# A change to a kernel

A Trainium2 kernel in Tile for eight cores. Each change is traced through the code before it is run; then its result is given, and at the end why.

## The inputs

From the reference program:

~~~python
kernel_name = 'mk_flamingo_gated_d1_seqx_r4_93889f'
~~~

The reference program's inputs, by name, type and shape, before any split over the cores:

~~~text
x: bfloat16 [32, 112, 256]
ctx_512: bfloat16 [32, 375, 128]
g_xattn: bfloat16 [1]
g_ffn: bfloat16 [1]
L0_xattn_Wq: bfloat16 [256, 1024]
L0_xattn_Wk: bfloat16 [128, 1024]
L0_xattn_Wv: bfloat16 [128, 1024]
L0_xattn_Wo: bfloat16 [1024, 256]
L0_xattn_bo: bfloat16 [256]
L0_ffn_router_w: bfloat16 [256, 14]
L0_ffn_rms_w: bfloat16 [14, 256]
L0_ffn_w1: bfloat16 [14, 256, 512]
L0_ffn_w2: bfloat16 [14, 512, 256]
L0_ffn_rms_w_s: bfloat16 [2, 256]
L0_ffn_w1_s: bfloat16 [2, 256, 512]
L0_ffn_w2_s: bfloat16 [2, 512, 256]
~~~

## The kernel

This version passes the check below.

~~~python
import concourse.tile as tile
import concourse.bass as bass
from concourse import mybir
from concourse.masks import make_identity
BF = mybir.dt.bfloat16
F32 = mybir.dt.float32
I32 = mybir.dt.int32
AF = mybir.ActivationFunctionType
ALU = mybir.AluOpType
AX = mybir.AxisListType
ET = mybir.EngineType
PSUM = bass.MemoryType.PSUM
NB, NT, D = 4, 112, 256
NTOK = NB * NT
NM, KV = 375, 128
MC = 125
NH, HD = 16, 64
NE, NR, HID = 16, 14, 512
CAP = 128
NBLK = -(-NTOK // CAP)
SL = 2 * NTOK
BLK = 128
NK = SL // BLK
LN_EPS, RMS_EPS, GATE_EPS = 1e-5, 1.1920929e-07, 1e-9
AXES = ("core_a", "core_b", "hbm")
def input_shard_spec():
    return {"x": (AXES, None, None), "ctx_512": (AXES, None, None)}
def kernel(tc, ins, outs):
    nc = tc.nc
    V, A, G, T, SP = nc.vector, nc.scalar, nc.gpsimd, nc.tensor, nc.sync
    out = outs[0]
    with tc.tile_pool(name="const", bufs=1) as cp, tc.tile_pool(name="work", bufs=2) as wp, \
            tc.tile_pool(name="pj", bufs=2, space=PSUM) as pj, \
            tc.manual_schedule(engines={ET.PE, ET.DVE, ET.Activation, ET.Pool}):
        apc = tc.tile_pool(name="att", bufs=1)
        ap = apc.__enter__()
        xt = cp.tile([NT, NB, D], BF, name="xt")
        ct = ap.tile([MC, NB, 3, KV], BF, name="ct")
        wk = ap.tile([128, 1024], BF, name="wk")
        wv = ap.tile([128, 1024], BF, name="wv")
        wq = ap.tile([128, 2, 1024], BF, name="wq")
        gx = cp.tile([128, 2], BF, name="gx")
        bo = cp.tile([128, D], BF, name="bo")
        rtw = cp.tile([128, 2, NR], BF, name="rtw")
        rws = cp.tile([NE, D], BF, name="rws")
        wo = cp.tile([128, 8, D], BF, name="wo")
        w1 = cp.tile([128, NE, 2, HID], BF, name="w1")
        w2 = cp.tile([128, NE, 4, D], BF, name="w2")
        cx = ins["ctx_512"][:, :, :].rearrange("b (p c) d -> p b c d", c=3)
        A.dma_start(out=xt[:], in_=ins["x"][:, :, :].rearrange("b n d -> n b d"))
        SP.dma_start(out=wk[:], in_=ins["L0_xattn_Wk"][:, :])
        A.dma_start(out=ct[:, 0:2], in_=cx[:, 0:2])
        SP.dma_start(out=wv[:], in_=ins["L0_xattn_Wv"][:, :])
        A.dma_start(out=ct[:, 2:4], in_=cx[:, 2:4])
        SP.dma_start(out=wq[:], in_=ins["L0_xattn_Wq"][:, :].rearrange("(k p) f -> p k f", p=128))
        SP.dma_start(out=gx[:, 0:1], in_=ins["g_xattn"][:].rearrange("(a b) -> a b", a=1).to_broadcast([128, 1]))
        SP.dma_start(out=gx[:, 1:2], in_=ins["g_ffn"][:].rearrange("(a b) -> a b", a=1).to_broadcast([128, 1]))
        SP.dma_start(out=bo[:], in_=ins["L0_xattn_bo"][:].rearrange("(a b) -> a b", a=1).to_broadcast([128, D]))
        SP.dma_start(out=rtw[:], in_=ins["L0_ffn_router_w"][:, :].rearrange("(k p) e -> p k e", p=128))
        SP.dma_start(out=rws[0:NR], in_=ins["L0_ffn_rms_w"][:, :])
        SP.dma_start(out=rws[NR:NE], in_=ins["L0_ffn_rms_w_s"][:, :])
        SP.dma_start(out=wo[:], in_=ins["L0_xattn_Wo"][:, :].rearrange("(k p) f -> p k f", p=128))
        for e in [14, 15] + list(range(NR)):
            s1 = ins["L0_ffn_w1"][e] if e < NR else ins["L0_ffn_w1_s"][e - NR]
            s2 = ins["L0_ffn_w2"][e] if e < NR else ins["L0_ffn_w2_s"][e - NR]
            SP.dma_start(out=w1[:, e], in_=s1.rearrange("(k p) f -> p k f", p=128))
            SP.dma_start(out=w2[:, e], in_=s2.rearrange("(k p) f -> p k f", p=128))
        cold = ap.tile([128, 128], BF, name="cold")
        V.memset(cold[:], 0.0)
        ident = cp.tile([128, 128], BF, name="ident")
        make_identity(nc, ident[:])
        A.preload_act_table_set("natural_log_exp_and_others")
        ones = cp.tile([128, 128], BF, name="ones")
        G.memset(ones[:], 1.0)
        mhalf = cp.tile([128, NB], F32, name="mhalf")
        G.memset(mhalf[:], -0.5)
        tg = cp.tile([128, 2], F32, name="tg")
        rwf = cp.tile([128, 2, NE], F32, name="rwf")
        load = {"A": 0.0, "V": 0.0}
        def evac(out_, in_, n):
            ca, cv = 0.05 + n * 0.833e-3, 0.07 + n * 1.04e-3
            if load["A"] + ca <= load["V"] + cv:
                load["A"] += ca
                A.copy(out_, in_)
            else:
                load["V"] += cv
                V.tensor_copy(out_, in_)
        xT = ap.tile([128, 2, NTOK], BF, name="xT")
        cT = ap.tile([128, NB * NM], BF, name="cT")
        QT = ap.tile([128, 8, NTOK], BF, name="QT")
        wkT = ap.tile([128, 8, 128], BF, name="wkT")
        QK = ap.tile([128, 2, 8, NTOK], BF, name="QK")
        VT = [ap.tile([MC, 3, NH * HD], BF, name="VT%d" % b) for b in range(NB)]
        xb = cp.tile([NT, NB, D], F32, name="xb")
        x1 = cp.tile([NT, NB, D], F32, name="x1")
        xr = cp.tile([NT, NB, D], BF, name="xr")
        xrT = cp.tile([128, 2, NTOK], BF, name="xrT")
        inv2 = cp.tile([NT, NB], F32, name="inv2")
        oh = cp.tile([NT, NB, 2, NR], BF, name="oh")
        gt = cp.tile([NT, NB, 2, NR], BF, name="gt")
        mask = cp.tile([NT, NB, NR], BF, name="mask")
        gsum = cp.tile([NT, NR], BF, name="gsum")
        gate = cp.tile([NT, NB, 2], F32, name="gate")
        lg = cp.tile([NT, NB, NR], F32, name="lg")
        ex = cp.tile([NT, NB, NR], F32, name="ex")
        m8 = cp.tile([NT, NB, 8], F32, name="m8")
        pos = cp.tile([NT, NB, 2], F32, name="pos")
        off = cp.tile([1, 16], F32, name="off")
        offi = cp.tile([1, 16], I32, name="offi")
        P = cp.tile([NT, NB, SL], BF, name="P")
        PG = cp.tile([NT, NB, SL], BF, name="PG")
        hsh = cp.tile([128, 2, 4, NTOK], BF, name="hsh")
        hs = {e: hsh[:, e - 14] for e in (14, 15)}
        key = cp.tile([1, 2, 32], F32, name="key")
        mvx = cp.tile([NT, NB, 2], F32, name="mvx")
        rsx = cp.tile([NT, NB], F32, name="rsx")
        mv2 = cp.tile([NT, NB, 2], F32, name="mv2")
        big = cp.tile([128, 4 * NT], F32, name="big")
        ok = cp.tile([128, 1], BF, name="ok")
        ci = cp.tile([1, 4], I32, name="ci")
        cw = cp.tile([1, 4], F32, name="cw")
        cf = cp.tile([1, 16], F32, name="cf")
        over = cp.tile([1, NBLK, NR], F32, name="over")
        step = cp.tile([1, NBLK, NR], F32, name="step")
        OT, hj = [None] * NB, []
        def mm(out_, lhsT, rhs, start, stop):
            m = lhsT.shape[-1]
            for r in (slice(0, 64), slice(64, m)):
                T.matmul(out_[r], lhsT[:, r], rhs, start=start, stop=stop, skip_group_check=True)
        def pjt(shape, dt, name):
            return pj.tile(shape, dt, name=name, tag="pj")
        with tc.tile_pool(name="p1", bufs=6, space=PSUM) as p1:
            def p1t(shape, dt, name):
                return p1.tile(shape, dt, name=name, tag="p1")
            def ctx_t(b, eng):
                pt = p1t([128, 3, 128], BF, "ptc")
                for c in range(3):
                    T.transpose(pt[:, c, 0:MC], ct[:, b, c, :], ident[:MC, :MC])
                o = cT[:, b * NM:(b + 1) * NM].rearrange("p (c m) -> p c m", c=3)
                if eng is A:
                    A.copy(o, pt[:, :, 0:MC])
                else:
                    V.tensor_copy(o, pt[:, :, 0:MC])
            def proj_q(j):
                pq = p1t([128, 512], F32, "pq")
                for k in range(2):
                    T.matmul(pq[:, 0:NTOK], wq[:, k, j * 128:(j + 1) * 128], xT[:, k, :], start=(k == 0), stop=(k == 1))
                evac(QT[:, j, :], pq[:, 0:NTOK], NTOK)
            def wk_t(i):
                pt = p1t([128, 4, 128], BF, "ptk")
                for j in range(4):
                    T.transpose(pt[:, j, :], wk[:, (i * 4 + j) * 128:(i * 4 + j + 1) * 128], ident[:])
                evac(wkT[:, i * 4:(i + 1) * 4, :], pt[:], 512)
            def proj_qk(j):
                pq = [p1t([128, 512], F32, "pqk") for o in range(2)]
                for o in range(2):
                    r = slice(o * 64, o * 64 + 64)
                    T.matmul(pq[o][:, 0:NTOK], wkT[r, j, :], QT[r, j, :], start=True, stop=True)
                for o in range(2):
                    evac(QK[:, o, j, :], pq[o][:, 0:NTOK], NTOK)
            def proj_v(b, c, g, p1t=p1t, copy=None):
                pv = p1t([128, 512], F32, "pv")
                (mm if copy else T.matmul)(pv[:MC, :], cT[:, b * NM + c * MC: b * NM + (c + 1) * MC],
                                           wv[:, g * 512:(g + 1) * 512], start=True, stop=True)
                (copy or (lambda o, i: evac(o, i, 512)))(VT[b][:, c, g * 512:(g + 1) * 512], pv[:MC, :])
            def x_t(b, xn):
                pt = p1t([128, 2, NT], BF, "ptx")
                for k in range(2):
                    T.transpose(pt[:, k, :], xn[:, k * 128:(k + 1) * 128], ident[:NT, :NT])
                evac(xT[:, :, b * NT:(b + 1) * NT], pt[:], 2 * NT)
            def warm_up(n):
                pw = p1t([128, 64], F32, "pw")
                for i in range(n):
                    T.matmul(pw[:], cold[:], cold[:, 0:64], start=True, stop=True)
            load["V"] += 0.3
            vs = [(b, c, g) for b in range(NB) for c in range(3) for g in range(2)]
            for b in range(NB):
                st = wp.tile([NT, 6], F32, name="st", bufs=4)
                V.bn_stats(out=st[:], in_=xt[:, b, :])
                V.bn_aggr(out=mvx[:, b, :], in_=st[:])
            G.tensor_scalar_add(rsx[:], mvx[:, :, 1], LN_EPS)
            G.tensor_tensor(rsx[:], rsx[:], mhalf[:NT], op=ALU.pow)
            load["V"] += 2.6
            warm_up(44)
            wk_t(0)
            wk_t(1)
            warm_up(16)
            ctx_t(0, A)
            ctx_t(1, A)
            load["A"] += 0.7
            for v in vs[0:5]:
                proj_v(*v)
            xns = []
            for b in range(NB):
                xn = wp.tile([NT, D], BF, name="xn", bufs=4)
                V.tensor_scalar(xn[:], xt[:, b, :], mvx[:, b, 0:1], rsx[:, b:b + 1], op0=ALU.subtract, op1=ALU.mult)
                xns.append(xn)
            load["V"] += 1.0
            for v in vs[5:9]:
                proj_v(*v)
            for b in range(NB):
                x_t(b, xns[b])
            ctx_t(2, A)
            ctx_t(3, V)
            load["A"] += 0.4
            load["V"] += 0.4
            for v in vs[9:12]:
                proj_v(*v)
            for j in range(8):
                proj_q(j)
                if j:
                    proj_qk(j - 1)
            proj_qk(7)
        euler = cp.tile([NT, NR], F32, name="euler")
        G.memset(euler[:], 2.718281828459045)
        tri = cp.tile([NT, NT], BF, name="tri")
        G.memset(tri[:], 1.0)
        G.affine_select(out=tri[:], in_=tri[:], compare_op=ALU.is_gt, fill=0.0, base=0,
                        pattern=[[1, NT]], channel_multiplier=-1)
        ioti = ap.tile([NT, SL], I32, name="ioti")
        G.iota(ioti[:], pattern=[[1, SL]], base=0, channel_multiplier=0)
        iot = cp.tile([NT, SL], mybir.dt.float16, name="iot")
        G.tensor_copy(iot[:], ioti[:])
        ioe = cp.tile([NT, NR], F32, name="ioe")
        G.tensor_copy(ioe[:], ioti[:, 0:NR])
        G.memset(big[:], 0.0)
        G.memset(cw[:], 0.0)
        G.memset(cf[:], -1e6)
        G.memset(off[:], 0.0)
        G.memset(key[:], -1e6)
        for n in range(NBLK):
            G.memset(step[:, n, :], float(n * CAP))
        A.activation(tg[:], gx[:], AF.Exp, scale=2.0)
        V.tensor_scalar(tg[:], tg[:], 1.0, None, op0=ALU.add)
        V.reciprocal(tg[:], tg[:])
        V.tensor_scalar(tg[:], tg[:], -2.0, 1.0, op0=ALU.mult, op1=ALU.add)
        bog = wp.tile([NT, D], F32, name="bog", bufs=1)
        G.tensor_scalar(bog[:], bo[:NT, :], tg[:NT, 0:1], None, op0=ALU.mult)
        for b in range(NB):
            G.tensor_tensor(xb[:, b, :], bog[:], xt[:, b, :], op=ALU.add)
        def out_proj(b):
            py = pjt([128, 512], F32, "py")
            for j in range(8):
                mm(py[:NT, 0:D], OT[b][:, j, :], wo[:, j, :], start=(j == 0), stop=(j == 7))
            V.scalar_tensor_tensor(out=x1[:, b, :], in0=py[:NT, 0:D], scalar=tg[:NT, 0:1], in1=xb[:, b, :],
                                   op0=ALU.mult, op1=ALU.add)
            st = wp.tile([NT, 6], F32, name="st", bufs=4)
            V.bn_stats(out=st[:], in_=x1[:, b, :])
            V.bn_aggr(out=mv2[:, b, :], in_=st[:])
            s = wp.tile([NT, 1], F32, name="s2")
            G.tensor_scalar(s[:], mv2[:, b, 1:2], 1.0 + RMS_EPS, RMS_EPS * LN_EPS, op0=ALU.mult, op1=ALU.add)
            G.tensor_tensor(s[:], s[:], mhalf[:NT, 0:1], op=ALU.pow)
            r = wp.tile([NT, 1], F32, name="r2")
            G.tensor_scalar_add(r[:], mv2[:, b, 1:2], LN_EPS)
            G.tensor_tensor(r[:], r[:], s[:], op=ALU.mult)
            G.tensor_tensor(r[:], r[:], s[:], op=ALU.mult)
            G.tensor_tensor(inv2[:, b:b + 1], r[:], mhalf[:NT, 0:1], op=ALU.pow)
            load["V"] += 0.8
            return s
        def norm2(b, s):
            V.tensor_scalar(xr[:, b, :], x1[:, b, :], mv2[:, b, 0:1], s[:], op0=ALU.subtract, op1=ALU.mult)
            load["V"] += 0.4
        def xr_t(b):
            ptr = pjt([128, 2, NT], BF, "ptr")
            for k in range(2):
                for r in (0, 64):
                    T.transpose(ptr[r:r + 64, k, :], xr[:, b, k * 128 + r:k * 128 + r + 64], ident[:NT, :NT])
            V.tensor_copy(xrT[:, :, b * NT:(b + 1) * NT], ptr[:])
            load["V"] += 0.3
        def choose(lgb, mb, ohb, gtb, maskb):
            ix = wp.tile([NT, 8], mybir.dt.uint32, name="ix")
            ixf = wp.tile([NT, 2], F32, name="ixf")
            V.max_index(out=ix[:], in_max=mb, in_values=lgb)
            V.tensor_copy(ixf[:], ix[:, 0:2])
            i0, i1 = ioe[:].unsqueeze(1).to_broadcast([NT, 2, NR]), ixf[:].unsqueeze(2).to_broadcast([NT, 2, NR])
            V.tensor_tensor(ohb, i0, i1, op=ALU.is_equal)
            V.tensor_tensor(gtb, i0, i1, op=ALU.is_gt)
            V.tensor_tensor(maskb, ohb[:, 0, :], ohb[:, 1, :], op=ALU.add)
        def route(b):
            pl = pjt([NT, NR], F32, "pl")
            for k in range(2):
                mm(pl[:], xrT[:, k, b * NT:(b + 1) * NT], rtw[:, k, :], start=(k == 0), stop=(k == 1))
            V.tensor_copy(lg[:, b, :], pl[:])
            V.max(out=m8[:, b, :], in_=lg[:, b, :])
            choose(lg[:, b, :], m8[:, b, :], oh[:, b], gt[:, b], mask[:, b, :])
            load["V"] += 0.6
        def place():
            with nc.allow_low_precision("small whole numbers"):
                V.tensor_reduce(out=gsum[:], in_=gt[:].rearrange("p b j e -> p e (b j)"), axis=AX.X, op=ALU.add)
            pp = pjt([NT, NB, NR], F32, "pp")
            T.matmul(pp[:], tri[:], mask[:], start=True, stop=False, skip_group_check=True)
            for c in range(NB - 1):
                T.matmul(pp[:, c + 1:, :], ones[:NT, :NT], mask[:, c, :].unsqueeze(1).to_broadcast([NT, NB - 1 - c, NR]),
                         start=False, stop=False, skip_group_check=True)
            T.matmul(pp[:], ones[:NT, :NT], gsum[:].unsqueeze(1).to_broadcast([NT, NB, NR]),
                     start=False, stop=True, skip_group_check=True)
            pm = wp.tile([NT, NB, 2, NR], F32, name="pm", bufs=1)
            V.tensor_tensor(pm[:], oh[:], pp[:].unsqueeze(2).to_broadcast([NT, NB, 2, NR]), op=ALU.mult)
            V.tensor_reduce(out=pos[:], in_=pm[:], axis=AX.X, op=ALU.add)
            return pp
        def offsets(pp):
            V.tensor_scalar(off[:, 0:NR], pp[0:1, 0, :], 0.0, float(SL), op0=ALU.max, op1=ALU.min)
            V.tensor_copy(offi[:, 0:NR], off[:, 0:NR])
        def onehot(b, out_, gated, half=None):
            if half != 1:
                hj[:] = [wp.tile([NT, SL], BF, name="h%d" % j, bufs=2) for j in range(2)]
            h = hj
            for j in range(2) if half != 1 else ():
                if gated:
                    V.tensor_scalar(h[j][:], iot[:], pos[:, b, j:j + 1], gate[:, b, j:j + 1], op0=ALU.is_equal,
                                    op1=ALU.mult)
                else:
                    V.tensor_scalar(h[j][:], iot[:], pos[:, b, j:j + 1], None, op0=ALU.is_equal)
            if half != 0:
                V.tensor_tensor(out_[:, b, :], h[0][:], h[1][:], op=ALU.add)
            load["V"] += 1.2 if half is None else 0.6
        def gate_exp(b):
            G.tensor_scalar(ex[:, b, :], lg[:, b, :], m8[:, b, 0:1], inv2[:, b:b + 1], op0=ALU.subtract, op1=ALU.mult)
            G.tensor_tensor(ex[:, b, :], euler[:], ex[:, b, :], op=ALU.pow)
        def gates(exb, ohb, gateb, n):
            z = wp.tile([NT, 2, NB], F32, name="z", bufs=1)
            mk = wp.tile([NT, NB, NR], F32, name="mk", bufs=1)
            V.tensor_reduce(out=z[:, 0, 0:n], in_=exb, axis=AX.X, op=ALU.add)
            V.tensor_tensor(mk[:, 0:n], exb, ohb, op=ALU.mult)
            V.tensor_reduce(out=z[:, 1, 0:n], in_=mk[:, 0:n], axis=AX.X, op=ALU.add)
            V.scalar_tensor_tensor(out=z[:, 0, 0:n], in0=z[:, 0, 0:n], scalar=GATE_EPS, in1=z[:, 1, 0:n], op0=ALU.mult,
                                   op1=ALU.add)
            V.tensor_scalar(z[:, 0, 0:n], z[:, 0, 0:n], 1.0, None, op0=ALU.add)
            V.reciprocal(gateb[:, :, 0], z[:, 0, 0:n])
            V.tensor_tensor(gateb[:, :, 1], gateb[:, :, 0], z[:, 1, 0:n], op=ALU.mult)
        def rw_t():
            ptw = pjt([128, 2, NE], BF, "ptw")
            for k in range(2):
                T.transpose(ptw[:, k, :], rws[:, k * 128:(k + 1) * 128], ident[:NE, :NE])
            V.tensor_copy(rwf[:], ptw[:])
        def check_sums():
            t = wp.tile([128, 2], F32, name="ck", bufs=1)
            V.tensor_reduce(out=t[:, 0:1], in_=big[:], axis=AX.X, op=ALU.add)
            V.tensor_reduce(out=t[:NT, 1:2], in_=mv2[:, :, 1], axis=AX.X, op=ALU.add)
            V.scalar_tensor_tensor(out=t[:NT, 0:1], in0=t[:NT, 1:2], scalar=1e-5, in1=t[:NT, 0:1],
                                   op0=ALU.mult, op1=ALU.add)
            V.tensor_scalar(ok[:], t[:, 0:1], 1e25, None, op0=ALU.is_le)
        def check():
            pc = pjt([128, 16], F32, "pc")
            T.matmul(pc[:, 0:1], ones[:], ok[:], start=True, stop=True)
            V.tensor_tensor(cf[:, 0:NR - 1], off[:, 1:NR], off[:, 0:NR - 1], op=ALU.subtract)
            V.tensor_scalar(cf[:, NR - 1:NR], off[:, NR - 1:NR], -1.0, float(SL), op0=ALU.mult, op1=ALU.add)
            V.tensor_scalar(cf[:, 0:NR], cf[:, 0:NR], -float(CAP), None, op0=ALU.add)
            V.tensor_tensor(over[:], cf[:, 0:NR].unsqueeze(1).to_broadcast([1, NBLK, NR]), step[:], op=ALU.is_gt)
            V.tensor_reduce(out=cw[:, 0:1], in_=over[:].rearrange("p a e -> p (a e)"), axis=AX.X, op=ALU.add)
            V.tensor_scalar(cw[:, 1:2], pc[0:1, 0:1], -1.0, 128.0, op0=ALU.mult, op1=ALU.add)
            V.tensor_tensor(cw[:, 2:3], cw[:, 0:1], cw[:, 1:2], op=ALU.add)
            V.tensor_copy(ci[:], cw[:])
        def scale_w1(e, eng=V):
            for k in range(2):
                if eng is A:
                    A.mul(w1[:, e, k, :], w1[:, e, k, :], rwf[:, k, e:e + 1])
                else:
                    eng.tensor_scalar(w1[:, e, k, :], w1[:, e, k, :], rwf[:, k, e:e + 1], None, op0=ALU.mult)
            if eng is V:
                load["V"] += 0.7
        def shared_up(e, b, tag="h"):
            ph = pft(tag, "ph" + tag)
            for j in range(4):
                for k in range(2):
                    T.matmul(ph[:, j * NT:(j + 1) * NT], w1[:, e, k, j * 128:(j + 1) * 128], xrT[:, k, b * NT:(b + 1) * NT],
                             start=(k == 0 and j == 0), stop=(k == 1), skip_group_check=True)
            A.activation(hs[e][:, :, b * NT:(b + 1) * NT], ph[:, 0:4 * NT].rearrange("p (j t) -> p j t", j=4), AF.Silu)
        later = {}
        def at(i, fn):
            later.setdefault(i, []).append(fn)
        U = [(b, g, c) for b in range(NB) for g in range(2) for c in range(3)]
        with tc.tile_pool(name="pa", bufs=1, space=PSUM, reuse_waits="tile") as pa:
            pt_of, po_of = {}, {}
            def scores(v, defer=False):
                u, o = divmod(v, 2)
                if u >= len(U):
                    return lambda: None
                b, g, c = U[u]
                ps = pa.tile([MC, 4, NT], F32, name="ps", bufs=3)
                mm(ps, cT[:, b * NM + c * MC:b * NM + (c + 1) * MC],
                   QK[:, o, g * 4:(g + 1) * 4, b * NT:(b + 1) * NT], True, True)
                if o == 0:
                    pt_of[u] = wp.tile([MC, 2, 4 * NT], BF, name="pt", bufs=3)
                def exps():
                    A.activation(pt_of[u][:, o, :].rearrange("p (j t) -> p j t", j=4), ps[:], AF.Exp, scale=HD ** -0.5)
                    load["A"] += 0.43
                if defer:
                    return exps
                exps()
            def values(u):
                b, g, c = U[u]
                if c == 0:
                    po_of[b, g] = (pa.tile([128, 4, NT], F32, name="po", bufs=2),
                                   pa.tile([128, 4 * NT], F32, name="pd", bufs=1))
                (po, pd), pt = po_of[b, g], pt_of.pop(u)
                def sums():
                    for o in range(2):
                        r = slice(o * 64, o * 64 + 64)
                        T.matmul(pd[r, :], ones[:MC, 0:64], pt[:, o, :], start=(c == 0), stop=(c == 2),
                                 skip_group_check=True)
                if c:
                    sums()
                for jj in range(4):
                    for o in range(2):
                        h = g * 8 + jj * 2 + o
                        r = slice(o * 64, o * 64 + 64)
                        T.matmul(po[r, jj, :], VT[b][:, c, h * HD:(h + 1) * HD], pt[:, o, jj * NT:(jj + 1) * NT],
                                 start=(c == 0 and jj == 0), stop=(c == 2), skip_group_check=True)
                if c == 0:
                    sums()
            def recip(b, g, between):
                if g == 0:
                    OT[b] = wp.tile([128, 8, NT], BF, name="OT")
                rd = wp.tile([128, 4 * NT], F32, name="rd", bufs=3)
                A.activation(rd[:], po_of[b, g][1][:], AF.Ln)
                between()
                A.activation(rd[:], rd[:], AF.Exp, scale=-1.0)
                load["A"] += 0.9
                return rd
            def normalise(b, g, rd):
                V.tensor_tensor(OT[b][:, g * 4:(g + 1) * 4, :], po_of.pop((b, g))[0][:],
                                rd[:].rearrange("p (j t) -> p j t", j=4), op=ALU.mult)
                load["V"] += 0.55
            at(3, rw_t)
            for u, v in zip((0, 1, 2, 3, 4, 5, 6, 8, 9, 11, 14, 15), vs[12:24]):
                at(u, lambda v=v: proj_v(*v, pjt, V.tensor_copy))
            for i, e in enumerate((14, 15)):
                at(5 + i, lambda e=e: scale_w1(e))
            for i, e in enumerate(range(4, 10)):
                at((10, 13, 16, 17, 21, 22)[i], lambda e=e: scale_w1(e))
            box = {}
            for v in range(3):
                scores(v)
            for u, (b, g, c) in enumerate(U):
                for fn in later.pop(u, []):
                    fn()
                scores(2 * u + 3)
                last = scores(2 * u + 4, c == 2)
                values(u)
                if c == 2:
                    rd = recip(b, g, last)
                    at(u + 1, lambda b=b, g=g, rd=rd: normalise(b, g, rd))
                    at(u + 1 + 3 * g, lambda rd=rd: G.tensor_tensor(big[:], big[:], rd[:], op=ALU.add))
                    if g == 1:
                        at(u + 2, lambda b=b: box.update({b: out_proj(b)}))
                        at(u + 3, lambda b=b: norm2(b, box[b]))
                        at(u + 5, lambda b=b: xr_t(b))
                        at(u + 7, lambda b=b: route(b))
                        if b < 2:
                            at(u + 10, lambda b=b: gate_exp(b))
        apc.__exit__(None, None, None)
        with tc.tile_pool(name="pf", bufs=1, space=PSUM, reuse_waits="tile") as pf, \
                tc.tile_pool(name="ffn", bufs=1, reuse_waits="tile") as fp:
            acc = [pf.tile([NT, 2, D], F32, name="acc%d" % i) for i in range(2)]
            def shared_down(b, es=(14, 15)):
                for e in es:
                    for j in range(4):
                        T.matmul(acc[b // 2][:, b % 2, :], hs[e][:, j, b * NT:(b + 1) * NT], w2[:, e, j, :],
                                 start=(e == 14 and j == 0 and b % 2 == 0), stop=False, skip_group_check=True)
            PT = fp.tile([BLK, NK, NTOK], BF, name="PT")
            ysb = fp.tile([BLK, NK, D], BF, name="ysb")
            XT = fp.tile([128, 2, SL + CAP], BF, name="XT")
            yT = fp.tile([128, 2, SL + CAP], BF, name="yT")
            V.memset(XT[:, :, SL:], 0.0)
            hT, pg = {}, {}
            def pft(tag, name):
                return pf.tile([128, 512], F32, name=name, tag=tag, bufs=2)
            def gather(b):
                for k in range(2):
                    for i in range(2):
                        if b == 0:
                            pg[k, i] = pjt([128, 512], F32, "pg") if k else pft("y", "pgy")
                        T.matmul(pg[k, i][:, 0:NTOK], xr[:, b, k * 128:(k + 1) * 128], P[:, b, i * NTOK:(i + 1) * NTOK],
                                 start=(b == 0), stop=(b == NB - 1))
            def gathered():
                for i in range(2):
                    for k in range(2):
                        evac(XT[:, k, i * NTOK:(i + 1) * NTOK], pg[k, i][:, 0:NTOK], NTOK)
            def up(w, o, h):
                ph = pft("h", "ph2")
                for j in range(4):
                    for k in range(2):
                        T.matmul(ph[:, j * CAP:(j + 1) * CAP], w[:, k, j * 128:(j + 1) * 128], XT[:, k, bass.ds(o, CAP)],
                                 start=(k == 0 and j == 0), stop=(k == 1), skip_group_check=True)
                A.activation(h[:], ph[:, 0:4 * CAP].rearrange("p (j c) -> p j c", j=4), AF.Silu)
            def down(w, o, h):
                py = pft("y", "pye")
                for d in range(2):
                    for j in range(4):
                        T.matmul(py[:, d * CAP:(d + 1) * CAP], w[:, j, d * 128:(d + 1) * 128], h[:, j, :],
                                 start=(d == 0 and j == 0), stop=(j == 3), skip_group_check=True)
                V.tensor_copy(yT[:, :, bass.ds(o, CAP)], py[:, 0:2 * CAP].rearrange("p (d c) -> p d c", d=2))
                load["V"] += 0.35
            def pt_t(k):
                pt = pjt([BLK, NTOK], BF, "ptt")
                for b in range(NB):
                    T.transpose(pt[:, b * NT:(b + 1) * NT], PG[:, b, k * BLK:(k + 1) * BLK], ident[:NT, :NT])
                evac(PT[:, k, :], pt[:], NTOK)
            def y_t(k, tag):
                tag = "hyp"[tag % 3]
                pt = pjt([128, 512], F32, "ptyp") if tag == "p" else pft(tag, "pty" + tag)
                pt = pt[:].bitcast(BF)[:, 0:D]
                for d in range(2):
                    T.transpose(pt[:, d * 128:(d + 1) * 128], yT[:, d, k * BLK:(k + 1) * BLK], ident[:])
                evac(ysb[:, k, :], pt, D)
            left = {}
            for i in sorted(later):
                left[i - len(U)] = later[i]
            def run(i):
                for fn in left.pop(i, []):
                    fn()
            run(0)
            A.preload_act_table_set("silu_and_others")
            shared_up(14, 0)
            shared_up(15, 0)
            shared_up(14, 1, "y")
            shared_up(15, 1, "y")
            run(1)
            shared_down(0)
            shared_up(14, 2)
            shared_up(15, 2)
            run(2)
            gate_exp(2)
            run(3)
            shared_down(1, (14,))
            run(4)
            shared_down(1, (15,))
            run(6)
            gate_exp(3)
            shared_up(14, 3)
            shared_up(15, 3)
            for e in range(4):
                scale_w1(e, A)
            for e in range(10, NR):
                scale_w1(e, G)
            shared_down(2, (14,))
            pp = place()
            assert not left, left.keys()
            onehot(0, P, False)
            offsets(pp)
            for b in range(1, NB):
                onehot(b, P, False)
            shared_down(2, (15,))
            shared_down(3)
            gather(0)
            _, offs = nc.values_load_multi_w_load_instructions(
                offi[0:1, 0:NR], engines=[ET.PE, ET.DVE], min_val=0, max_val=SL,
                skip_runtime_bounds_check_because="clamped to 0 .. SL by offsets()")
            gather(1)
            gather(2)
            gather(3)
            load["A"] = load["V"] = 0.0
            gathered()
            for e in range(NR):
                hT[e] = wp.tile([128, 4, CAP], BF, name="hT", bufs=3)
                up(w1[:, e], offs[e], hT[e])
                load["A"] += 0.48
                if e:
                    down(w2[:, e - 1], offs[e - 1], hT[e - 1])
                if e == 0:
                    gates(ex[:], oh[:, :, 1, :], gate, NB)
                if 1 <= e <= 8:
                    onehot((e - 1) // 2, PG, True, (e - 1) % 2)
                if e == 9:
                    check_sums()
                    load["A"] = load["V"] = 0.0
                if e == 11:
                    check()
                if e >= 10:
                    pt_t(e - 10)
            down(w2[:, NR - 1], offs[NR - 1], hT[NR - 1])
            for k in range(4, NK):
                pt_t(k)
            for k in range(NK):
                y_t(k, k)
            def at1(t, i):
                return t[:, bass.ds(i, 1)].rearrange("p a d -> p (a d)")
            def at2(t, i):
                return t[:, bass.ds(i, 1)].rearrange("p a j d -> p (a j d)")
            def more(sp):
                mx8 = sp.tile([1, 8], F32, name="mx8")
                ix8 = sp.tile([1, 8], mybir.dt.uint32, name="ix8")
                ixf = sp.tile([1, 4], F32, name="ixf1")
                oh1 = sp.tile([1, 2, 32], F32, name="oh1")
                ei = sp.tile([1, 2], I32, name="ei")
                V.max(out=mx8[:], in_=key[:, 0, :])
                V.max_index(out=ix8[:], in_max=mx8[:], in_values=key[:, 0, :])
                V.tensor_copy(ixf[:, 0:1], ix8[:, 0:1])
                V.tensor_scalar(oh1[:, 0], iot[0:1, 0:32], ixf[:, 0:1], None, op0=ALU.is_equal)
                V.tensor_tensor(oh1[:, 1], key[:, 1], oh1[:, 0], op=ALU.mult)
                V.tensor_reduce(out=ixf[:, 1:2], in_=oh1[:, 1], axis=AX.X, op=ALU.add)
                V.tensor_copy(ei[:, 1:2], ixf[:, 1:2])
                V.tensor_scalar(ixf[:, 2:3], ixf[:, 0:1], 16.0, -16.0, op0=ALU.is_ge, op1=ALU.mult)
                V.tensor_tensor(ixf[:, 2:3], ixf[:, 2:3], ixf[:, 0:1], op=ALU.add)
                V.tensor_copy(ei[:, 0:1], ixf[:, 2:3])
                V.tensor_scalar(oh1[:, 1], oh1[:, 0], -float(CAP), None, op0=ALU.mult)
                V.tensor_tensor(key[:, 1], key[:, 1], oh1[:, 1], op=ALU.add)
                V.tensor_scalar(oh1[:, 1, 0:16], oh1[:, 1, 0:16], 1e6, None, op0=ALU.mult)
                V.tensor_tensor(key[:, 0], key[:, 0], oh1[:, 1], op=ALU.add)
                e = nc.values_load(ei[0:1, 0:1], min_val=0, max_val=NR - 1)
                o = nc.values_load(ei[0:1, 1:2], min_val=0, max_val=SL)
                w1e = sp.tile([128, 2, HID], BF, name="w1e")
                w2e = sp.tile([128, 4, D], BF, name="w2e")
                SP.dma_start(out=w1e[:], in_=w1[:, bass.ds(e, 1)].rearrange("p a k f -> p (a k) f"))
                SP.dma_start(out=w2e[:], in_=w2[:, bass.ds(e, 1)].rearrange("p a k f -> p (a k) f"))
                h2 = sp.tile([128, 4, CAP], BF, name="h2")
                up(w1e, o, h2)
                down(w2e, o, h2)
            def keys():
                V.tensor_copy(key[:, 0, 16:], cf[:])
                V.tensor_tensor(key[:, 1, 16:], cf[:], off[:], op=ALU.add)
            def redo_batch(sp, b, wks, wvs, wqs, zero):
                cs = sp.tile([MC, 3, KV], BF, name="cs")
                SP.dma_start(out=cs[:], in_=cx[:, bass.ds(b, 1)].rearrange("p a c d -> p (a c) d"))
                cTs = sp.tile([128, NM], BF, name="cTs")
                xs = sp.tile([NT, D], BF, name="xs")
                xTs = sp.tile([128, 2, NT], BF, name="xTs")
                st1 = sp.tile([NT, 4], F32, name="st1")
                pc = pjt([128, 3, 128], BF, "pcs")
                for c in range(3):
                    T.transpose(pc[:, c, 0:MC], cs[:, c, :], ident[:MC, :MC])
                V.tensor_copy(cTs[:].rearrange("p (c m) -> p c m", c=3), pc[:, :, 0:MC])
                V.tensor_copy(st1[:, 0:2], at1(mvx, b))
                V.tensor_copy(st1[:, 2:3], rsx[:, bass.ds(b, 1)])
                V.tensor_scalar(xs[:], at1(xt, b), st1[:, 0:1], st1[:, 2:3], op0=ALU.subtract, op1=ALU.mult)
                px = pjt([128, 2, NT], BF, "pxs")
                for k in range(2):
                    T.transpose(px[:, k, :], xs[:, k * 128:(k + 1) * 128], ident[:NT, :NT])
                V.tensor_copy(xTs[:], px[:])
                py = acc[0][:, 0, :]
                T.matmul(py, zero[:, 0:NT], zero[:, 0:D], start=True, stop=False, skip_group_check=True)
                with tc.For_i(0, 8) as j:
                    wj = sp.tile([128, 5, D], BF, name="wj")
                    V.tensor_copy(wj[:, 0, 0:128], wks[:, bass.ds(j * 128, 128)])
                    for k in range(2):
                        V.tensor_copy(wj[:, 1 + k, 0:128], wqs[:, k, bass.ds(j * 128, 128)])
                    V.tensor_copy(wj[:, 3, 0:128], wvs[:, bass.ds(j * 128, 128)])
                    Vj = sp.tile([MC, 3, 128], BF, name="Vj")
                    pv = pjt([MC, 3, 128], F32, "pvs")
                    for c in range(3):
                        T.matmul(pv[:, c, :], cTs[:, c * MC:(c + 1) * MC], wj[:, 3, 0:128], start=(c == 0), stop=(c == 2),
                                 skip_group_check=True)
                    V.tensor_copy(Vj[:], pv[:])
                    Kj = sp.tile([128, NM], BF, name="Kj")
                    Qj = sp.tile([128, NT], BF, name="Qj")
                    pk = pft("h", "pks")
                    T.matmul(pk[:, 0:NM], wj[:, 0, 0:128], cTs[:], start=True, stop=True)
                    V.tensor_copy(Kj[:], pk[:, 0:NM])
                    pq = pft("y", "pqs")
                    for k in range(2):
                        T.matmul(pq[:, 0:NT], wj[:, 1 + k, 0:128], xTs[:, k, :], start=(k == 0), stop=(k == 1))
                    V.tensor_copy(Qj[:], pq[:, 0:NT])
                    ob = sp.tile([NT, 2, HD], BF, name="obj")
                    for o in range(2):
                        r = slice(o * 64, o * 64 + 64)
                        ps = pft("h", "pss")
                        T.matmul(ps[:NT, 0:NM], Qj[r, :], Kj[r, :], start=True, stop=True)
                        mx = sp.tile([NT, 2], F32, name="mx")
                        V.tensor_reduce(out=mx[:, 0:1], in_=ps[:NT, 0:NM], axis=AX.X, op=ALU.max)
                        V.tensor_scalar(mx[:, 0:1], mx[:, 0:1], -(HD ** -0.5), None, op0=ALU.mult)
                        pr = sp.tile([NT, NM], BF, name="pr")
                        A.activation(pr[:], ps[:NT, 0:NM], AF.Exp, bias=mx[:, 0:1], scale=HD ** -0.5,
                                     accum_out=mx[:, 1:2])
                        pt = pjt([128, 3, 128], BF, "pts")
                        for c in range(3):
                            T.transpose(pt[:MC, c, 0:NT], pr[:, c * MC:(c + 1) * MC], ident[:NT, :NT])
                        prT = sp.tile([MC, 3, NT], BF, name="prT")
                        V.tensor_copy(prT[:], pt[:MC, :, 0:NT])
                        po = pft("y", "pos")
                        for c in range(3):
                            T.matmul(po[:NT, 0:HD], prT[:, c, :], Vj[:, c, r], start=(c == 0), stop=(c == 2))
                        V.reciprocal(mx[:, 1:2], mx[:, 1:2])
                        V.tensor_scalar(ob[:, o, :], po[:NT, 0:HD], mx[:, 1:2], None, op0=ALU.mult)
                    V.tensor_copy(wj[:, 4, :], at1(wo, j))
                    pt = pjt([128, NT], BF, "pto")
                    T.transpose(pt[:], ob[:].rearrange("p a d -> p (a d)"), ident[:NT, :NT])
                    oj = sp.tile([128, NT], BF, name="oj")
                    V.tensor_copy(oj[:], pt[:])
                    T.matmul(py, oj[:], wj[:, 4, :], start=False, stop=False, skip_group_check=True)
                x1b = sp.tile([NT, D], F32, name="x1b")
                V.scalar_tensor_tensor(out=x1b[:], in0=py, scalar=tg[:NT, 0:1], in1=at1(xb, b),
                                       op0=ALU.mult, op1=ALU.add)
                V.tensor_copy(at1(x1, b), x1b[:])
                st = sp.tile([NT, 6], F32, name="st6")
                V.bn_stats(out=st[:], in_=x1b[:])
                V.bn_aggr(out=st1[:, 0:2], in_=st[:])
                rr = sp.tile([NT, 3], F32, name="rr")
                G.tensor_scalar(rr[:, 0:1], st1[:, 1:2], 1.0 + RMS_EPS, RMS_EPS * LN_EPS, op0=ALU.mult, op1=ALU.add)
                G.tensor_tensor(rr[:, 0:1], rr[:, 0:1], mhalf[:NT, 0:1], op=ALU.pow)
                G.tensor_scalar_add(rr[:, 1:2], st1[:, 1:2], LN_EPS)
                G.tensor_tensor(rr[:, 1:2], rr[:, 1:2], rr[:, 0:1], op=ALU.mult)
                G.tensor_tensor(rr[:, 1:2], rr[:, 1:2], rr[:, 0:1], op=ALU.mult)
                G.tensor_tensor(rr[:, 1:2], rr[:, 1:2], mhalf[:NT, 0:1], op=ALU.pow)
                xrb = sp.tile([NT, D], BF, name="xrb")
                V.tensor_scalar(xrb[:], x1b[:], st1[:, 0:1], rr[:, 0:1], op0=ALU.subtract, op1=ALU.mult)
                V.tensor_copy(at1(xr, b), xrb[:])
                ptr = pjt([128, 2, NT], BF, "ptr2")
                for k in range(2):
                    T.transpose(ptr[:, k, :], xrb[:, k * 128:(k + 1) * 128], ident[:NT, :NT])
                V.tensor_copy(xTs[:], ptr[:])
                V.tensor_copy(xrT[:, :, bass.ds(b * NT, NT)], ptr[:])
                pl = pjt([NT, NR], F32, "pl2")
                for k in range(2):
                    T.matmul(pl[:], xTs[:, k, :], rtw[:, k, :], start=(k == 0), stop=(k == 1))
                lgb = sp.tile([NT, 2, NR], F32, name="lgb")
                mxb = sp.tile([NT, 8], F32, name="mxb")
                V.tensor_copy(lgb[:, 0, :], pl[:])
                V.max(out=mxb[:], in_=lgb[:, 0, :])
                ohb = sp.tile([NT, 2, 2, NR], BF, name="ohb")
                mkb = sp.tile([NT, NR], BF, name="mkb")
                choose(lgb[:, 0, :], mxb[:], ohb[:, 0], ohb[:, 1], mkb[:])
                V.tensor_copy(at2(oh, b), ohb[:, 0].rearrange("p j e -> p (j e)"))
                V.tensor_copy(at2(gt, b), ohb[:, 1].rearrange("p j e -> p (j e)"))
                V.tensor_copy(at1(mask, b), mkb[:])
                V.tensor_scalar(lgb[:, 0, :], lgb[:, 0, :], mxb[:, 0:1], rr[:, 1:2], op0=ALU.subtract, op1=ALU.mult)
                A.activation(lgb[:, 1, :], lgb[:, 0, :], AF.Exp)
                V.tensor_copy(at1(ex, b), lgb[:, 1, :])
            def redo(sp):
                wks = sp.tile([128, 1024], BF, name="wks")
                wvs = sp.tile([128, 1024], BF, name="wvs")
                wqs = sp.tile([128, 2, 1024], BF, name="wqs")
                SP.dma_start(out=wks[:], in_=ins["L0_xattn_Wk"][:, :])
                SP.dma_start(out=wvs[:], in_=ins["L0_xattn_Wv"][:, :])
                SP.dma_start(out=wqs[:], in_=ins["L0_xattn_Wq"][:, :].rearrange("(k p) f -> p k f", p=128))
                zero = sp.tile([128, 512], BF, name="zero")
                V.memset(zero[:], 0.0)
                with tc.For_i(0, NB) as b:
                    redo_batch(sp, b, wks, wvs, wqs, zero)
                with tc.For_i(0, 4) as j:
                    for e in (14, 15):
                        wj = sp.tile([128, 2, 128], BF, name="wj1")
                        V.tensor_copy(wj[:], w1[:, e, :, bass.ds(j * 128, 128)])
                        ph = pft("h", "phr")
                        for k in range(2):
                            T.matmul(ph[:, 0:NTOK], wj[:, k, :], xrT[:, k, :], start=(k == 0), stop=(k == 1))
                        A.activation(at1(hs[e], j), ph[:, 0:NTOK], AF.Silu)
                for i in range(2):
                    T.matmul(acc[i][:].rearrange("p a d -> p (a d)"), zero[:, 0:NT], zero[:], start=True, stop=False,
                             skip_group_check=True)
                    with tc.For_i(0, 2) as q:
                        hq = sp.tile([128, 4, NT], BF, name="hq")
                        w2q = sp.tile([128, 4, D], BF, name="w2q")
                        with tc.For_i(0, 2) as e:
                            V.tensor_copy(hq[:], hsh[:, bass.ds(e, 1), :, bass.ds(q * NT + 2 * i * NT, NT)].rearrange(
                                "p a j t -> p (a j) t"))
                            V.tensor_copy(w2q[:], w2[:, bass.ds(e + 14, 1)].rearrange("p a k f -> p (a k) f"))
                            for k in range(4):
                                T.matmul(acc[i][:, bass.ds(q, 1), :].rearrange("p a d -> p (a d)"), hq[:, k, :],
                                         w2q[:, k, :], start=False, stop=False, skip_group_check=True)
                offsets(place())
                gates(ex[:], oh[:, :, 1, :], gate, NB)
                for b in range(NB):
                    onehot(b, P, False)
                for k in range(2):
                    for i in range(2):
                        pg[k, i] = pjt([128, 512], F32, "pg") if k else pft("y", "pgy")
                        T.matmul(pg[k, i][:], zero[:, 0:128], zero[:], start=True, stop=False, skip_group_check=True)
                with tc.For_i(0, NB) as b:
                    Pb = sp.tile([NT, SL], BF, name="Pb")
                    xrb = sp.tile([NT, D], BF, name="xrc")
                    V.tensor_copy(Pb[:], at1(P, b))
                    V.tensor_copy(xrb[:], at1(xr, b))
                    for k in range(2):
                        for i in range(2):
                            T.matmul(pg[k, i][:, 0:NTOK], xrb[:, k * 128:(k + 1) * 128], Pb[:, i * NTOK:(i + 1) * NTOK],
                                     start=False, stop=False, skip_group_check=True)
                gathered()
                for b in range(NB):
                    onehot(b, PG, True)
                with tc.For_i(0, NK) as k:
                    pgk = sp.tile([NT, NB, BLK], BF, name="pgk")
                    V.tensor_copy(pgk[:], PG[:, :, bass.ds(k * BLK, BLK)])
                    pt = pjt([BLK, NTOK], BF, "ptt")
                    for b in range(NB):
                        T.transpose(pt[:, b * NT:(b + 1) * NT], pgk[:, b, :], ident[:NT, :NT])
                    V.tensor_copy(at1(PT, k), pt[:])
                check()
                V.tensor_scalar(key[:, 0, 0:NR], ioe[0:1, :], -1e3, 1e6, op0=ALU.mult, op1=ALU.add)
                V.tensor_copy(key[:, 1, 0:NR], off[:, 0:NR])
                V.tensor_scalar(cw[:, 0:1], cw[:, 0:1], float(NR), None, op0=ALU.add)
                V.tensor_copy(ci[:], cw[:])
            r = nc.values_load(ci[0:1, 2:3], min_val=0, max_val=1 << 12)
            with tc.If(r > 0):
                with tc.tile_pool(name="slow", bufs=1) as sp:
                    r = nc.values_load(ci[0:1, 1:2], min_val=0, max_val=128)
                    with tc.If(r > 0):
                        redo(sp)
                    keys()
                    r = nc.values_load(ci[0:1, 0:1], min_val=0, max_val=NR * NBLK)
                    with tc.For_i(0, r):
                        more(sp)
                    with tc.For_i(0, NK) as k:
                        yk = sp.tile([128, 2, BLK], BF, name="yk")
                        V.tensor_copy(yk[:], yT[:, :, bass.ds(k * BLK, BLK)])
                        pt = pjt([128, 512], F32, "ptyp")[:].bitcast(BF)[:, 0:D]
                        for d in range(2):
                            T.transpose(pt[:, d * 128:(d + 1) * 128], yk[:, d, :], ident[:])
                        V.tensor_copy(at1(ysb, k), pt)
            ob2 = [fp.tile([NT, D], BF, name="ob2%d" % b) for b in range(NB)]
            every = [fp.tile([NT, 8, D], BF, name="every%d" % b) for b in range(NB)]
            with tc.collective(replica_groups=[list(range(8))], shared_outs=[t[:] for t in every], sems=NB) as cc:
                for b in (0, 2, 1, 3):
                    for k in range(NK):
                        T.matmul(acc[b // 2][:, b % 2, :], PT[:, k, b * NT:(b + 1) * NT], ysb[:, k, :],
                                 start=False, stop=(k == NK - 1), skip_group_check=True)
                    V.scalar_tensor_tensor(out=ob2[b][:], in0=acc[b // 2][:, b % 2, :], scalar=tg[:NT, 1:2],
                                           in1=x1[:, b, :], op0=ALU.mult, op1=ALU.add)
                    cc.remote_dma_broadcast_einops(every[b][:], ob2[b][:], remote_sem=cc.sems[b],
                                                   repeat="R p f -> S p R f")
                for b in (0, 2, 1, 3):
                    cc.wait_inc(cc.sems[b], 16, acquire=[every[b][:]])
                    (SP if b % 2 else A).dma_start(
                        out=out[:, :, :].rearrange("(r b) n d -> b n r d", b=NB)[b], in_=every[b][:])
~~~

## The check

Each version is built for the chip and then run in the instruction-level simulator with its race detector on. The run must end, and the outputs must be finite and agree with the reference within bounds. A version can fail by a data race, a semaphore race, a deadlock, NaN or inf, wrong values, a read of memory that it has not written, or a refusal by the build. The simulator fills memory that was never written with NaN and refuses most reads of bytes that still belong to an earlier tile. Tile gives a tile its slot at its first write; tiles of one tag take their slots in the order in which the code first writes them, while other ready work may be reordered; a deadlock over slots is found when the kernel is built.

## Change 1, to the kernel above

~~~diff
--- before.py
+++ after.py
@@ -2,6 +2,8 @@
 import concourse.bass as bass
 from concourse import mybir
 from concourse.masks import make_identity
+from concourse.libnrt import PhysicalAddress, logical_to_physical_core_id
+from concourse.kernels.custom_comms.operand import get_peer_info
 BF = mybir.dt.bfloat16
 F32 = mybir.dt.float32
 I32 = mybir.dt.int32
@@ -806,9 +808,16 @@
                                  start=False, stop=(k == NK - 1), skip_group_check=True)
                     V.scalar_tensor_tensor(out=ob2[b][:], in0=acc[b // 2][:, b % 2, :], scalar=tg[:NT, 1:2],
                                            in1=x1[:, b, :], op0=ALU.mult, op1=ALU.add)
-                    cc.remote_dma_broadcast_einops(every[b][:], ob2[b][:], remote_sem=cc.sems[b],
-                                                   repeat="R p f -> S p R f")
-                for b in (0, 2, 1, 3):
-                    cc.wait_inc(cc.sems[b], 16, acquire=[every[b][:]])
-                    (SP if b % 2 else A).dma_start(
-                        out=out[:, :, :].rearrange("(r b) n d -> b n r d", b=NB)[b], in_=every[b][:])
+                for arm in tc.SwitchCoreId(engines=[ET.Pool, ET.SP], n=128):
+                    rank = arm.logical % 8
+                    chip = [PhysicalAddress.from_phys(logical_to_physical_core_id(arm.logical - rank + r, arm.node_id_4),
+                                                      node_id=arm.node_id_4) for r in range(8)]
+                    to = get_peer_info(arm.pa, chip[0])
+                    for b in (0, 2, 1, 3):
+                        cc.remote_dma(every[b][:, rank, :], ob2[b][:], remote_sem=cc.sems[b], pid=to.peer_pid, routing_id=to.peer_routing_id,
+                                      dma_engine_mask=to.peer_dma_mask)
+                    if rank == 0:
+                        for b in (0, 2, 1, 3):
+                            n = sum(bin(get_peer_info(c, chip[0]).peer_dma_mask).count("1") for c in chip)
+                            cc.wait_inc(cc.sems[b], n, acquire=[every[b][:]])
+                            SP.dma_start(out=out[:, :, :].rearrange("(r b) n d -> b n r d", b=NB)[b], in_=every[b][:])
~~~

### Trace

1. The diff in order.
   - Imports: `PhysicalAddress`, `logical_to_physical_core_id` and `get_peer_info` are added. No memory is touched.
   - Inside `for b in (0, 2, 1, 3)`: `cc.remote_dma_broadcast_einops(every[b][:], ob2[b][:], ...)` is removed. The matmuls into `acc` and the VectorE write of `ob2[b]` stay.
   - After that loop: a `tc.SwitchCoreId(engines=[ET.Pool, ET.SP], n=128)` loop with `rank`, `chip` and `to`.
   - In each arm: four `cc.remote_dma` calls from `ob2[b]` to `every[b][:, rank, :]` with `cc.sems[b]`.
   - Under `rank == 0`: four waits with a computed `n`, and four output DMAs, all on SP.

2. Names. `ET.Pool` and `ET.SP` come from the existing `ET`. `arm.logical`, `arm.pa` and `arm.node_id_4` come from the switch object, whose definition is not printed. For `arm.logical` 0, 5 and 127, `rank` is 0, 5 and 7. The first core of the group, `arm.logical - rank`, is 0, 0 and 120. So `chip` always lists eight consecutive logical cores, and `chip[0]` is the group's rank 0. This agrees with `replica_groups=[list(range(8))]` for the running group.

3. Shapes. `ob2[b]` is [112, 256] bf16 and `every[b]` is [112, 8, 256]. The slice `every[b][:, rank, :]` is [112, 256], with partitions in dim 0 and 512 contiguous bytes per partition at offset 512·rank. Rank 0 uses bytes 0..511, rank 3 uses 1536..2047, and rank 7 uses 3584..4095, the end of the 4096-byte row. The eight senders write disjoint ranges that together fill the tile. Both ends are SBUF, which DMA may touch; no PSUM operand is passed.

4. Does moving the sends after the loop lose an order on `ob2` or `acc`? The order is b = 0, 2, 1, 3. For b = 0 the four matmuls go to `acc[0][:, 0, :]`, then VectorE reads that half and writes `ob2[0]`. For b = 1 TensorE writes the other half of the same bank, `acc[0][:, 1, :]`, after the read for b = 0. Those lines are unchanged, and Tile serializes two engines on one bank of a tensor. The sends read `ob2[b]`, whose tracked writer is the VectorE instruction, so each send depends on it. `ob2` consists of four separate tiles and none is written again. The move costs overlap at most.

5. Which rank writes which bytes? The old broadcast `repeat="R p f -> S p R f"` placed sender R at index R of `every` on every S. The new call places sender `rank` at index `rank` on `chip[0]`, because `to` is computed from `chip[0]` on every arm. On rank 0 the filled tile is therefore the same as before. On ranks 1 to 7 nothing arrives in `every`, and nothing reads it there, since the output DMA sits under `if rank == 0`. No unwritten SBUF byte is read.

6. Semaphore arithmetic. The old wait was 16 from eight senders, which is two increments per sender. The new `n` is the sum over eight senders c of the set bits in `get_peer_info(c, chip[0]).peer_dma_mask`. Each sender passes `dma_engine_mask=to.peer_dma_mask`, and `to` is `get_peer_info(arm.pa, chip[0])`. If `arm.pa` is the physical address of the running core, the same function on the same pair yields the mask used and the mask counted. The Trainium skill's DMA page states that each participating SDMA engine posts a +1, ordered after that engine's data. With one increment per mask bit, the total is exactly `n`. Masks of two bits would give 8·2 = 16, matching the removed constant. The body of `cc.remote_dma` is not printed, so any other rule for increments cannot be established here.

7. Could a partial count satisfy the wait? Every `cc.sems[b]` has one send per rank and one wait, on rank 0, for the whole sum. The wait cannot pass with a sender missing, since `n` includes all of them. The four b use four semaphores (`sems=NB`), so b = 2 arriving first does not fill the count for b = 0. On ranks 1 to 7 no sender targets those semaphores, so no count remains unread.

8. Does rank 0 send to itself before waiting? Its arm issues the four sends with `to` describing core 0 to core 0, then the waits. The sends do not depend on the waits, so no cycle forms: ranks 1 to 7 send and finish, and rank 0 receives. Whether `get_peer_info` accepts equal ends is in code that is not printed; the removed broadcast also delivered a share to its own core.

9. Receiver readiness. A remote write into `every` on core 0 must not land before its slot is free there. `shared_outs=[t[:] for t in every]` remains on the collective, so its ready signals still cover these tiles. Each arm names `every[b]` as a destination.

10. Engines. `cc.wait_inc(..., acquire=[every[b][:]])` precedes the DMA that reads the acquired tile. The old A queue share is gone because Activation is not among the switch engines, and all four output DMAs are on SP, which is listed. A plain SBUF-to-DRAM copy on SP is legal. The DRAM view `[b]` is [112, 8, 256], equal to `every[b]`, and the four views are disjoint.

11. What of `out` on ranks 1 to 7? It is no longer written there, while formerly each core wrote all 32 batches. If the check reads each core's copy, those copies hold NaN. The printed lines have an `input_shard_spec` and no output spec, so `out` is one full, unsharded array, of which rank 0's copy is complete and correct. Which copies the check reads is not printed.

12. X-bar transposes beside remote writes are a hang listed by the Trainium skill. The kernel's transposes are `T.transpose`, on TensorE, so that condition is absent.

13. Weighing. Data placement, the counts and the ordering hold for rank 0. The riskiest new access is rank 0's read of `every[b]`, closed by the wait on the summed mask bits with `acquire`. What remains open is the unwritten `out` on seven cores, which would show as NaN if those copies were compared, and the self-send through `get_peer_info`. No printed line makes either fail, so the forecast is a narrow pass.

Verdict before the run: it passes the check (chance of passing: 57 in 100).

### Result

The version passed the check.

## Why change 1 passed

A near version read memory that it had not written, or went out of bounds:

~~~text
concourse.bass_interp.WorkerFailure: Worker process crashed during simulation: 2 (exit code 1), 3 (exit code 1), 4 (exit code 1), 6 (exit code 1), 7 (exit code 1), 8 (exit code 1)
Worker 2 raised RuntimeError: Attempt to read data for sbuf tensor every0_2465 (id: 243) accessed memory that's potentially conflicting with
- QT_181 (line 92, id: 26)
- wkT_182 (line 93, id: 27)
(The other workers' errors are in this exception's `raised`, and on stderr.)
~~~

From that version to this one:

~~~diff
--- before.py
+++ after.py
@@ -809,5 +809,5 @@
                     V.scalar_tensor_tensor(out=ob2[b][:], in0=acc[b // 2][:, b % 2, :], scalar=tg[:NT, 1:2],
                                            in1=x1[:, b, :], op0=ALU.mult, op1=ALU.add)
-                for arm in tc.SwitchCoreId(engines=[ET.Pool], n=128):
+                for arm in tc.SwitchCoreId(engines=[ET.Pool, ET.SP], n=128):
                     rank = arm.logical % 8
                     chip = [PhysicalAddress.from_phys(logical_to_physical_core_id(arm.logical - rank + r, arm.node_id_4),
@@ -821,5 +821,3 @@
                             n = sum(bin(get_peer_info(c, chip[0]).peer_dma_mask).count("1") for c in chip)
                             cc.wait_inc(cc.sems[b], n, acquire=[every[b][:]])
-                for b in (0, 2, 1, 3):
-                    (SP if b % 2 else A).dma_start(
-                        out=out[:, :, :].rearrange("(r b) n d -> b n r d", b=NB)[b], in_=every[b][:])
+                            SP.dma_start(out=out[:, :, :].rearrange("(r b) n d -> b n r d", b=NB)[b], in_=every[b][:])
~~~

The riskiest place is the output DMA's read of `every[b]`. Every arm computes `to` from `chip[0]`, so all eight cores push into rank 0's `every[b]` and nothing arrives in ranks 1 to 7.

The passing version issues `SP.dma_start(...)` under `if rank == 0:`, right after `cc.wait_inc(cc.sems[b], n, acquire=[every[b][:]])`, with `ET.SP` among the switch engines. By default `cc.wait_inc` executes nothing; it makes this core's later reads of the acquired buffer wait for the count. Rank 0's DMA therefore waits for `n`, summed over the eight senders' masks towards `chip[0]`, and the eight slices `every[b][:, rank, :]` fill the tile first.

The near version kept the announcement under `rank == 0` but issued the four output DMAs after the join, on every core. Worker 2's message is a read of `every0` whose bytes potentially conflict with `QT` and `wkT`, earlier tiles of the pool closed by `apc.__exit__`. That fits a core whose `every[0]` nobody filled; which rank worker 2 is, the message does not say. A dependent after the join waits for the largest count that any arm announced, and the join pads the other arms up to it. Rank 0's DMA would thus still have waited for `n`, while the DMAs of ranks 1 to 7 were let through although no data was sent to those cores.

The deciding rule, that a read of bytes still belonging to an earlier tile is refused, comes from the check and the message; who writes them comes from the code.

The trace in hindsight. The forecast was right. Step 5 decided it: pushes go only to `chip[0]`, and the only readers sit under `if rank == 0`.

Step 4's "the four matmuls" is false: the loop is `for k in range(NK)`, and `NK` = 896 / 128 = 7, so seven per batch. Nothing rests on that count. Step 7's count is right, but steps 7 and 8 treat the `cc.wait_inc` calls as the waits themselves; `cc.wait_inc` only announces the count, and the output DMA, through `acquire=`, is what waits.

The pass settles step 11's doubt about `out` on ranks 1 to 7 for this check, and step 8's about the self-send in the simulator. Step 6's one increment per mask bit and step 11's unsharded `out` rested on lines not printed.

To carry over. When a broadcast to all cores becomes a push to one, check that every read of the receive buffer stays in that receiver's arm, after the announcement that acquires it.
